# A change to a kernel

A Trainium2 kernel in raw Bass. Each change is traced through the code before it is run; then its result is given, and at the end why.

## The inputs

From the reference program:

~~~python
kernel_name = 'mk_flamingo_gated_d1_seqx_r8_8a0301'
~~~

The reference program's inputs, by name, type and shape:

~~~text
x: float32 [128, 64, 128]
ctx_1024: float32 [128, 64, 128]
g_xattn: float32 [1]
g_ffn: float32 [1]
L0_xattn_W_q: float32 [128, 128]
L0_xattn_b_q: float32 [128]
L0_xattn_W_k: float32 [128, 128]
L0_xattn_b_k: float32 [128]
L0_xattn_W_v: float32 [128, 128]
L0_xattn_b_v: float32 [128]
L0_xattn_W_o: float32 [128, 128]
L0_xattn_b_o: float32 [128]
L0_ffn_w_red: float32 [128, 16]
L0_ffn_wg: float32 [8, 16]
L0_ffn_W1: float32 [8, 128, 256]
L0_ffn_b1: float32 [8, 256]
L0_ffn_W2: float32 [8, 256, 128]
L0_ffn_b2: float32 [8, 128]
~~~

## The kernel

This version passes the check below. Parts that the changes do not touch are left out, as marked.

~~~python
from contextlib import ExitStack
import concourse.bass as bass
from concourse import mybir
ALU = mybir.AluOpType
ACT = mybir.ActivationFunctionType
F32 = mybir.dt.float32
BF16 = mybir.dt.bfloat16
U32 = mybir.dt.uint32
I32 = mybir.dt.int32
AX_X = mybir.AxisListType.X
P = 128
D = 128
H = 16
DK = D // H
S = 64
B = 128
N = B * S
UNIT = P
CU = 4
CT = CU * UNIT
NC_ = N // CT
NU = N // UNIT
# ... lines 23 to 26 left out
EPS = 1e-5
ISC = float(DK) ** -0.5
NE = 8
GD = 16
HID = 256
HH = HID // P
# ... lines 33 to 38 stand in the diff
    with es:
        def sb(name, shape, dt=F32):
            return es.enter_context(nc.sbuf_tensor(name, shape, dt))
        def pb(name, shape, dt=F32):
            return es.enter_context(nc.psum_tensor(name, shape, dt))
        def sem(name):
            return es.enter_context(nc.semaphore(name))
        x_t = x.rearrange("(t two) s d -> (two s) t d", two=2)
        c_t = ctx_in.rearrange("(t two) s d -> (two s) t d", two=2)
        out_rows = out.rearrange("b s d -> (b s) d")
        records = nc.dram_tensor("records", [NT * P, RW], F32, kind="Internal").ap()
        ident = sb("ident", [P, P])
        w16 = sb("w16", [P, 2, G, GH, HR])
        wv = sb("wv", [P, D])
        wo = sb("wo", [P, 2, CJ, D])
        b16 = sb("b16", [P, 2, G])
# ... lines 55 to 61 stand in the diff
        ksum = sb("ksum", [P, 32])
        mhalf = sb("mhalf", [P, CU])
        tri = sb("tri", [P, P], BF16)
# ... lines 65 to 72 stand in the diff
        wred = sb("wred", [P, GD])
        wredT = sb("wredT", [GD, P])
        wgs = sb("wgs", [NE, GD])
        wg2 = sb("wg2", [NE, GD])
        wgn = sb("wgn", [NE, GD])
# ... lines 78 to 84 stand in the diff
        XR = sb("XR", [P, NU, RW])
        X = XR[:, :, 0:D]
        XC = [sb(f"XC{i}", [P, CU, D]) for i in range(2)]
        C = [sb(f"C{i}", [P, CU, D]) for i in range(2)]
        st = sb("st", [P, CU, 6])
# ... lines 90 to 96 stand in the diff
        Q16 = [sb(f"Q16{i}", [P, G, CT]) for i in range(2)]
        qb = sb("qb", [P, G, CT], BF16)
        kT = [sb(f"kT{i}", [P, G, CT]) for i in range(2)]
        kb = sb("kb", [P, G, CT], BF16)
        Kd = [sb(f"Kd{i}", [P, G, GH, CT], BF16) for i in range(2)]
        Qd = [sb(f"Qd{i}", [P, G, GH, CT]) for i in range(2)]
        V = [sb(f"V{i}", [P, CU, H, 32]) for i in range(2)]
        mx = sb("mx", [P, CU, G, GH, HR])
# ... lines 105 to 116 stand in the diff
        w2 = kd0[:, NE * HID:2 * NE * HID].rearrange("p (e m c) -> p e m c", e=NE, m=HH)
        b2r = kd1[:, 0:NE * D].rearrange("p (e c) -> p e c", e=NE)
        qd0 = Qd[0][:, :, :, :].rearrange("p g h t -> p (g h t)")
        rr = [qd0[:, RW * i:RW * i + RW] for i in range(NB)]
        at = RW * NB
        fo = [qd0[:, at + D * i:at + D * i + D] for i in range(NB)]
        at += D * NB
        ft, fx, fxT = ([qd0[:, at + D * (2 * k + i):at + D * (2 * k + i) + D] for i in range(2)] for k in range(3))
        at += 6 * D
        w1s = [qd0[:, at + HID * i:at + HID * i + HID] for i in range(2)]
        at += 2 * HID
        fh = [qd0[:, at + HID * i:at + HID * i + HID].rearrange("p (m t) -> p m t", m=HH) for i in range(2)]
        cmpt = Qd[1][:, 0, 0:2, :].rearrange("p a b -> p (a b)")[:, 0:NT * NE].rearrange("p (t e) -> p t e", e=NE)
        oh = (Qd[1][:, 1, 0, :].bitcast(BF16))[:, 0:NU * NE].rearrange("p (u e) -> p u e", e=NE)
        s2p = [pb(f"s2p{i}", [P, 512]) for i in range(2)]
        s1p = [pb(f"s1p{i}", [P, 512]) for i in range(2)]
        pvp = pb("pvp", [P, 512])
        m0 = pb("m0", [P, 512])
        m1 = pb("m1", [P, 512])
        m2 = pb("m2", [P, 512])
        w_in = sem("w_in")
        memset_done = sem("memset_done")
        x_in = [sem(f"x_in{i}") for i in range(2)]
# ... lines 140 to 153 left out
        xb_ok = sem("xb_ok")
# ... lines 155 to 162 left out
        k_sb = sem("k_sb")
# ... lines 164 to 167 left out
        mx_ok = sem("mx_ok")
        mT_ps = sem("mT_ps")
        s2_ps = sem("s2_ps")
        pt_ok = sem("pt_ok")
        pv_ps = sem("pv_ps")
        rec_ok = sem("rec_ok")
        ot_ok = sem("ot_ok")
        o_ps = sem("o_ps")
        x1_ok = sem("x1_ok")
# ... lines 177 to 181 left out
        wgn_ok = sem("wgn_ok")
        wgT_ok = sem("wgT_ok")
        wc_ok = sem("wc_ok")
        chain = sem("chain")
        pchain = sem("pchain")
        gs1 = sem("gs1")
# ... lines 188 to 193 stand in the diff
        g_lg = sem("g_lg")
        g_lgv = sem("g_lgv")
        diff_ok = sem("diff_ok")
        ex_ok = sem("ex_ok")
        oh_ok = sem("oh_ok")
        cnt_ps = sem("cnt_ps")
# ... lines 200 to 207 left out
        f_w = sem("f_w")
        f_h = sem("f_h")
        f_g = sem("f_g")
        f_o = sem("f_o")
        f_t = sem("f_t")
        f_out = sem("f_out")
# ... lines 214 to 236 stand in the diff
            with eng.Fori(1, NT // NB, 1) as i:
                for q in range(NB):
                    step(NB * i + q, q, 2, True)
            for k in range(NT, NT + 2):
                step(k, k % NB, 3 if k > NT else 2, False)
        block = es.enter_context(nc.Block())
        @block.sync
        def _(sp):
            sp.wait_ge(memset_done, 1)
            sp.dma_start(wq[:, :], W_q).then_inc(w_in, 16)
            sp.dma_start(wk[:, :], W_k).then_inc(w_in, 16)
            sp.dma_start(wv[:, :], W_v).then_inc(w_in, 16)
            for i, b_ in enumerate((b_q, b_k)):
                sp.dma_start(brow[:, i, :, :, 0:DK], b_.rearrange("(o g h d) -> o g h d", o=1, g=G, h=GH)).then_inc(w_in, 16)
            for b in range(2):
                for j in range(CJ):
                    r = 32 * j + HR * b
                    sp.dma_start(wo[r:r + DK, b], W_o.rearrange("(j g d) n -> j d g n", j=CJ, g=4)[j]).then_inc(w_in, 16)
            sp.dma_start(bv[:, :], b_v.rearrange("(o n) -> o n", o=1).to_broadcast([P, D])).then_inc(w_in, 16)
            sp.dma_start(bo[:, :], b_o.rearrange("(o n) -> o n", o=1).to_broadcast([P, D])).then_inc(w_in, 16)
            sp.dma_start(gx[:, :], g_xattn.rearrange("(o n) -> o n", o=1).to_broadcast([P, 1])).then_inc(w_in, 16)
            sp.dma_start(gf[:, :], g_ffn.rearrange("(o n) -> o n", o=1).to_broadcast([P, 1])).then_inc(w_in, 16)
            sp.dma_start(wred[:, :], w_red).then_inc(w_in, 16)
            sp.dma_start(wgs[:, :], wg).then_inc(w_in, 16)
            sp.dma_start(b1s[:, :], b1.rearrange("e (m p) -> (e m) p", m=HH)).then_inc(w_in, 16)
# ... lines 262 to 273 stand in the diff
                        sp.wait_ge(memset_done, 2)
                    if not isinstance(s, int) or s >= 2:
                        sp.wait_ge(s1_ps, 2 * CU * (s - 1))
                    sp.wait_ge(kb_ok, 2 * s + 2)
                    for g in range(G):
# ... lines 279 to 284 stand in the diff
            for e in range(NE):
                sp.dma_start(w2[:, e], W2.rearrange("e (m p) c -> e p m c", m=HH)[e]).then_inc(we_in, 16)
            sp.dma_start(kd1[:, 0:NE * D],
                         b2.rearrange("(o e) c -> o (e c)", o=1).to_broadcast([P, NE * D])).then_inc(we_in, 16)
            sp.wait_ge(rec_out, 16 * NU)
            sp.wait_ge(g_lgv, NC_)
            def load(i, q):
                if not isinstance(i, int):
                    sp.wait_ge(scat[q], (i - q) * (16 // NB))
                sp.dma_start(rr[q], records[bass.ds(P * i, P), :]).then_inc(r_in[q], 16)
            for q in range(NB):
                load(q, q)
            with sp.Fori(1, NT // NB, 1) as k:
                for q in range(NB):
                    load(NB * k + q, q)
            for q in range(NB):
                sp.wait_ge(scat[q], 16 * (NT // NB))
        @block.gpsimd
        def _(pool):
            nc.gpsimd.memset(brow[:, :, :, :, :], 0.0).then_inc(pool_step, 1)
            nc.gpsimd.memset(one[:, :], 1.0)
            nc.gpsimd.memset(mhalf[:, :], -0.5)
# ... lines 307 to 309 left out
            nc.gpsimd.memset(ident[:, :], 0.0).then_inc(pool_step, 1)
            pool.wait_ge(pool_step, 2)
            nc.gpsimd.affine_select(out=ident[:, :], in_=ident[:, :], compare_op=ALU.not_equal, fill=1.0, base=0,
                                    pattern=[[-1, P]], channel_multiplier=1).then_inc(setup_p, 1)
            nc.gpsimd.memset(V[0][:, :, :, :], 0.0)
            nc.gpsimd.memset(V[1][:, :, :, :], 0.0).then_inc(setup_p, 1)
# ... lines 316 to 330 left out
            nc.gpsimd.iota(tile_i[:, :], pattern=[[1, NT]], base=0, channel_multiplier=0)
            nc.gpsimd.iota(token[:, :], pattern=[[P, NU]], base=0, channel_multiplier=1).then_inc(pchain, 1)
# ... lines 333 to 335 left out
            nc.gpsimd.tensor_copy(tile_no[:, :], tile_i[:, :])
            nc.gpsimd.tensor_copy(XR[:, :, R_ID].bitcast(I32), token[:, :])
            nc.gpsimd.memset(blank[:, R_ID:R_ID + 1].bitcast(I32), N).then_inc(pchain, 1)
            pool.wait_ge(pchain, 2)
            pool.dma_start(records.rearrange("(t p) w -> p t w", p=P),
                           blank[:, :].rearrange("p (o w) -> p o w", o=1).to_broadcast([P, NT, RW])).then_inc(fill_ok, 16)
            pool.wait_ge(nrm_ok, 1)
            nc.gpsimd.tensor_tensor(nrm[:, 1:2], nrm[:, 0:1], nrm[:, 3:4], ALU.pow).then_inc(nrm_ok, 1)
            pool.wait_ge(setup_a, 1)
            pool.wait_ge(w_in, 16 * NW)
            nc.gpsimd.tensor_scalar(tgbo[:, :], bo[:, :], tg[:, 0:1], None, ALU.mult).then_inc(pool_step, 1)
            pool.wait_ge(pool_step, 3)
            def norm(c, p):
                pool.wait_ge(stats, c + 1)
                nc.gpsimd.tensor_tensor(rstd[:, :], ve[:, :], mhalf[:, :], ALU.pow).then_inc(rstd_ok, 1)
                pool.wait_ge(rstd_ok, c + 1)
                if not isinstance(c, int) or c >= 1:
                    pool.wait_ge(xT_ps, c)
                settle(pool)
                for u in range(CU):
                    i = nc.gpsimd.tensor_scalar(xn[:, u, :], XC[p][:, u, :],
                                                mv[:, u, 0:1], rstd[:, u:u + 1], ALU.subtract, ALU.mult)
                i.then_inc(xn_ok, 1)
                for u in range(CU):
# ... lines 360 to 377 stand in the diff
            for u in range(NU):
                nc.gpsimd.indirect_dma_start(out=records, out_offset=bass.IndirectOffsetOnAxis(ap=pos[:, u:u + 1], axis=0),
                                             in_=XR[:, u, :], in_offset=None).then_inc(rec_out, 16)
            def scatter(i, q):
                pool.wait_ge(f_out, i + 1)
                settle(pool)
                nc.gpsimd.indirect_dma_start(
                    out=out_rows, out_offset=bass.IndirectOffsetOnAxis(ap=rr[q][:, R_ID:R_ID + 1].bitcast(U32), axis=0),
# ... lines 386 to 391 left out
        def _(act):
# ... lines 393 to 396 left out
            nc.scalar.activation(b16[:, 1, :], m0[:, G:2 * G], ACT.Copy).then_inc(setup_a, 1)
            act.wait_ge(setup_a, 3)
            nc.scalar.activation(tgf[:, :], gf[:, :], ACT.Tanh).then_inc(setup_a, 1)
            def exp(s, u):
                c = s - 2
                for g in range(G):
                    act.wait_ge(s2_ps, 2 * CU * c + 2 * u + g + 1)
                    if u < 2:
                        if not isinstance(s, int) or s >= 3:
                            act.wait_ge(pv_ps, CU * c + u - 1)
                    else:
# ... lines 408 to 416 stand in the diff
                if attend:
                    exp(s, 0)
                if proj:
                    if not isinstance(s, int) or s >= 1:
                        act.wait_ge(kd_in[1 - p], kd_count(s, p))
                    for g, m in enumerate((m0, m1)):
                        act.wait_ge(k_ps, 2 * s + g + 1)
                        nc.scalar.activation(kb[:, g, :], m[:, :], ACT.Identity, bias=b16[:, 1, g:g + 1]).then_inc(kb_ok, 1)
                if attend:
                    for u in range(1, CU):
                        exp(s, u)
                if proj:
                    for g, m in enumerate((m0, m1)):
                        nc.scalar.activation(kT[p][:, g, :], m[:, :], ACT.Identity, bias=b16[:, 1, g:g + 1]).then_inc(k_sb, 1)
                if peak:
                    if isinstance(s, int) and s == 1:
                        act.wait_ge(hm_ok, 3)
                    act.wait_ge(qm_ok, 2 * s)
                    for h in range(GH):
                        a = nc.scalar.activation(Qd[1 - p][:, 1, h, :], Q16[1 - p][:, 1, :], ACT.Copy, scale=hmask[:, h:h + 1])
                    a.then_inc(qd_a, 1)
                if proj:
                    for g, m in enumerate(s1p):
# ... lines 440 to 463 stand in the diff
                    i, p = k - 1, 1 - q % 2
                    e = act.value_load(eid[0:1, bass.ds(i, 1)], min_val=0, max_val=NE - 1)
                    act.wait_ge(f_h, i + 1)
                    if not isinstance(i, int) or i >= 2:
                        act.wait_ge(f_o, i - 1)
                    for m in range(HH):
                        a = nc.scalar.activation(fh[p][:, m, :], s1p[p][:, P * m:P * m + P], ACT.Gelu,
                                                 bias=b1c[:, bass.ds(e, 1), m])
# ... lines 472 to 474 left out
        def _(dve):
# ... lines 476 to 482 left out
            nc.vector.tensor_copy(w16[:, 0, :, :, 0:DK], wq[:, :].rearrange("p (g h d) -> p g h d", g=G, h=GH))
            nc.vector.tensor_copy(w16[:, 1, :, :, 0:DK], wk[:, :].rearrange("p (g h d) -> p g h d", g=G, h=GH)).then_inc(setup_v, 1)
            def stat(c, p):
                dve.wait_ge(x_in[p], 16 * (c // 2) + 16 if isinstance(c, int) else 8 * (c - p) + 16)
                if not isinstance(c, int) or c >= 1:
                    dve.wait_ge(xn_ok, c)
                for u in range(CU):
                    i = nc.vector.bn_stats(st[:, u, :], XC[p][:, u, :])
                i.then_inc(stat_step, 1)
                dve.wait_ge(stat_step, 2 * c + 1)
                settle(dve)
                for u in range(CU):
                    i = nc.vector.bn_aggr(mv[:, u, :], st[:, u, :])
                i.then_inc(stat_step, 1)
                dve.wait_ge(stat_step, 2 * c + 2)
                nc.vector.tensor_scalar_add(ve[:, :], mv[:, :, 1], EPS).then_inc(stats, 1)
            def peak_of(s, u):
                for g in range(G):
                    dve.wait_ge(s1_ps, 2 * CU * (s - 1) + 2 * u + g + 1)
                    if u == 0 and g == 0 and (not isinstance(s, int) or s >= 2):
                        dve.wait_ge(mT_ps, 2 * s - 2)
                    nc.vector.tensor_reduce(mx[:, u, g, :, DK], s1p[g][:, :].rearrange("p (h k) -> p h k", h=GH),
                                            AX_X, ALU.max).then_inc(mx_ok, 1)
            def norm_of(s, u):
                n = CU * (s - 2) + u
                dve.wait_ge(pv_ps, n + 1)
                nc.vector.reciprocal(rec[:, :], pvp[:, CJ * S:2 * CJ * S]).then_inc(rec_ok, 1)
                dve.wait_ge(rec_ok, n + 1)
                if u >= 2 or not isinstance(s, int) or s >= 3:
                    dve.wait_ge(o_ps, n - 1)
                nc.vector.tensor_tensor(OT[u % 2][:, :, :].rearrange("p g q -> p (g q)"), pvp[:, 0:CJ * S], rec[:, :],
                                        ALU.mult).then_inc(ot_ok, 1)
            def x1_of(s, u):
                n = CU * (s - 2) + u
                dve.wait_ge(o_ps, n + 1)
                dve.wait_ge(xb_ok, s - 1)
                xu = X[:, bass.ds(n, 1), :].rearrange("p o d -> p (o d)")
                nc.vector.scalar_tensor_tensor(out=xu, in0=m2[:, 0:D], scalar=tg[:, 0:1], in1=xu,
                                               op0=ALU.mult, op1=ALU.add).then_inc(x1_ok, 1)
            vc = [0]
            def link(i):
                vc[0] += 1
                i.then_inc(chain, 1)
                dve.wait_ge(chain, vc[0])
            nc.vector.memset(nrm[:, 3:4], 0.5)
            link(nc.vector.tensor_tensor(wg2[:, :], wgs[:, :], wgs[:, :], ALU.mult))
            nc.vector.tensor_reduce(nrm[:, 0:1], wg2[:, :], AX_X, ALU.add).then_inc(nrm_ok, 1)
            dve.wait_ge(nrm_ok, 2)
            link(nc.vector.tensor_scalar_max(nrm[:, 2:3], nrm[:, 1:2], 1e-4))
            link(nc.vector.reciprocal(nrm[:, 0:1], nrm[:, 2:3]))
# ... lines 533 to 549 stand in the diff
                    norm_of(s, 1)
                    x1_of(s, 0)
                if peak:
                    peak_of(s, 2)
                    peak_of(s, 3)
                if proj and (not isinstance(s, int) or s + 1 < NC_):
                    stat(s + 1, 1 - p)
                if attend:
                    norm_of(s, 2)
                    x1_of(s, 1)
                if peak:
                    for g, m in enumerate(s1p):
                        dve.wait_ge(mT_ps, 2 * (s - 1) + g + 1)
                        nc.vector.tensor_tensor(Q16[1 - p][:, g, :], Q16[1 - p][:, g, :], m[:, :],
                                                ALU.subtract).then_inc(qm_ok, 1)
                    dve.wait_ge(qm_ok, 2 * s - 1)
                    if isinstance(s, int) and s == 1:
                        dve.wait_ge(hm_ok, 3)
                    for h in range(GH):
                        i = nc.vector.tensor_scalar(Qd[1 - p][:, 0, h, :], Q16[1 - p][:, 0, :], hmask[:, h:h + 1], None, ALU.mult)
                    i.then_inc(qd_v, 1)
                if attend:
                    norm_of(s, 3)
                    x1_of(s, 2)
                if proj:
# ... lines 575 to 578 left out
                if attend:
                    x1_of(s, 3)
                if proj:
                    dve.wait_ge(v_ps, s + 1)
                    if isinstance(s, int) and s < 2:
                        dve.wait_ge(setup_p, 2)
                    for b in range(2):
                        r = slice(S * b, S * b + S)
                        i = nc.vector.tensor_tensor(
                            V[p][r, :, :, HR * b:HR * b + DK],
# ... lines 589 to 620 stand in the diff
            def wide(ap):
# ... lines 622 to 629 stand in the diff
            link(nc.vector.reciprocal(col(3), col(1)))
            link(nc.vector.tensor_tensor(col(4), col(2), col(3), ALU.mult))
            dve.wait_ge(setup_a, 4)
            nc.vector.tensor_scalar(XR[:, :, R_GATE], col(4), tgf[:, 0:1], None, ALU.mult).then_inc(gate_ok, 1)
            link(nc.vector.tensor_tensor(ky, ex, wide(col(2)), ALU.is_equal))
            link(nc.vector.tensor_tensor(ky, ky, per_expert(rank[:, :]), ALU.mult))
            link(nc.vector.tensor_reduce(col(5), ky, AX_X, ALU.max))
            nc.vector.tensor_tensor(oh[:, :, :], ky, wide(col(5)), ALU.is_equal).then_inc(oh_ok, 1)
            dve.wait_ge(cnt_ps, 2)
            nc.vector.tensor_copy(tot, m1[:, :].rearrange("p (u e) -> p u e", e=NE))
            link(nc.vector.tensor_copy(ta, m1[:, :].rearrange("p (u e) -> p u e", e=NE)))
            a, b, k = ta, tb, 1
            while k < NU:
                nc.vector.tensor_copy(b[:, 0:k, :], a[:, 0:k, :])
                link(nc.vector.tensor_tensor(b[:, k:NU, :], a[:, k:NU, :], a[:, 0:NU - k, :], ALU.add))
                a, b, k = b, a, 2 * k
            tl = lambda n: col(6 + n)[:, 0:NE]
            link(nc.vector.tensor_scalar_add(tl(0).bitcast(I32), a[:, NU - 1, :], float(P - 1)))
            link(nc.vector.tensor_single_scalar(tl(1).bitcast(I32), tl(0).bitcast(I32), 7, ALU.arith_shift_right))
            nc.vector.tensor_copy(tl(2), tl(1).bitcast(I32))
            link(nc.vector.tensor_copy(tl(3), tl(1).bitcast(I32)))
            c, d, k = 3, 4, 1
            while k < NE:
                nc.vector.tensor_copy(tl(d)[:, 0:k], tl(c)[:, 0:k])
                link(nc.vector.tensor_tensor(tl(d)[:, k:NE], tl(c)[:, k:NE], tl(c)[:, 0:NE - k], ALU.add))
                c, d, k = d, c, 2 * k
            link(nc.vector.tensor_tensor(tl(5), tl(c), tl(2), ALU.subtract))
            link(nc.vector.tensor_scalar_mul(tl(5), tl(5), float(P)))
            link(nc.vector.tensor_tensor(b, a, tot, ALU.subtract))
            link(nc.vector.tensor_tensor(b, b, per_expert(tl(5)), ALU.add))
            link(nc.vector.tensor_tensor(b, m0[:, :].rearrange("p (u e) -> p u e", e=NE), b, ALU.add))
            link(nc.vector.tensor_tensor(b, b, oh[:, :, :], ALU.mult))
            link(nc.vector.tensor_reduce(col(1), b, AX_X, ALU.add))
            nc.vector.tensor_copy(pos[:, :], col(1)).then_inc(pos_ok, 1)
            link(nc.vector.tensor_tensor(
# ... lines 665 to 668 left out
            nc.vector.tensor_scalar_min(eid[:, :], cnt, float(NE - 1)).then_inc(eid_ok, 1)
            dve.wait_ge(eid_ok, 1)
            dve.wait_ge(we_in, 16 * (2 + NE))
            def ft_norm(i, q):
# ... lines 673 to 679 left out
                nc.vector.tensor_scalar(fx[p], rr[q][:, 0:D], rr[q][:, R_MEAN:R_MEAN + 1], rr[q][:, R_RSTD:R_RSTD + 1],
                                        ALU.subtract, ALU.mult).then_inc(f_xn, 1)
            def ft_copy(i, q):
# ... lines 683 to 686 left out
                nc.vector.tensor_copy(fxT[p], s2p[p][:, 0:P]).then_inc(f_xT, 1)
            def stage(i, q):
# ... lines 689 to 692 left out
                nc.vector.tensor_copy(w1s[p], w1[:, bass.ds(e, 1), :].rearrange("p o h -> p (o h)")).then_inc(f_w, 1)
            def ft_out(i, q):
# ... lines 695 to 697 left out
                nc.vector.tensor_tensor(ft[p], (m0, m1)[p][:, 0:D], b2r[:, bass.ds(e, 1), :].rearrange("p o c -> p (o c)"),
                                        ALU.add).then_inc(f_t, 1)
# ... lines 700 to 702 left out
                nc.vector.scalar_tensor_tensor(out=fo[q], in0=ft[p], scalar=rr[q][:, R_GATE:R_GATE + 1],
                                               in1=rr[q][:, 0:D], op0=ALU.mult, op1=ALU.add).then_inc(f_out, 1)
# ... lines 705 to 725 left out
        def _(pe):
            pe.wait_ge(setup_p, 1)
            pe.wait_ge(w_in, 16 * NW)
            for g in range(2 * G):
                i = nc.tensor.matmul(m0[:, g:g + 1], brow[0:1, g // G, g % G].rearrange("p h r -> p (h r)"), one[0:1, 0:1],
                                     start=(g == 0), stop=True, skip_group_check=True)
            i.then_inc(setup_t, 1)
            nc.tensor.transpose(s1p[0][:, 0:NE * HH], b1s[:, :], ident[0:NE * HH, 0:NE * HH])
            nc.tensor.transpose(m1[0:GD, 0:P], wred[:, :], ident[:, :]).then_inc(setup_t, 1)
            pe.wait_ge(wgn_ok, 1)
            nc.tensor.transpose(m2[0:GD, 0:NE], wgn[:, :], ident[0:NE, 0:NE]).then_inc(setup_t, 1)
            pe.wait_ge(wgT_ok, 2)
            nc.tensor.matmul(pvp[:, 0:NE], wredT[:, :], wgT[:, :], start=True, stop=True).then_inc(setup_t, 1)
# ... lines 739 to 741 left out
            def scores2(s, u, p):
                for g in range(G):
                    n = 2 * CU * (s - 2) + 2 * u + g
                    if u or not isinstance(s, int) or s >= 3:
                        pe.wait_ge(pt_ok, n - 1)
                    if u == 0:
                        pe.wait_ge(qd_a if g else qd_v, s - 1)
                    for b in range(2):
                        t = slice(UNIT * u + S * b, UNIT * u + S * b + S)
                        i = nc.tensor.matmul(s2p[g][S * b:S * b + S, :].rearrange("p (h q) -> p h q", h=GH),
                                             kT[p][:, g, t], Qd[p][:, g, :, t], start=True, stop=True)
                    i.then_inc(s2_ps, 1)
            def scores1(s, u, p):
                for g in range(G):
                    n = 2 * CU * (s - 1) + 2 * u + g
                    if u or not isinstance(s, int) or s >= 2:
                        pe.wait_ge(mx_ok, n - 1)
                    for b in range(2):
                        t = slice(UNIT * u + S * b, UNIT * u + S * b + S)
                        i = nc.tensor.matmul(s1p[g][S * b:S * b + S, :].rearrange("p (h q) -> p h q", h=GH),
                                             qb[:, g, t], Kd[p][:, g, :, t], start=True, stop=True)
                    i.then_inc(s1_ps, 1)
            def values(s, u, p):
                n = CU * (s - 2) + u
                pe.wait_ge(pt_ok, 2 * n + 2)
                if u == 0:
                    pe.wait_ge(v_sb, s - 1)
                if u or not isinstance(s, int) or s >= 3:
                    pe.wait_ge(ot_ok, n)
                for j in range(CJ):
                    nc.tensor.matmul(pvp[32 * j:32 * j + 32, CJ * S:2 * CJ * S], ksum[:, :],
                                     PT[u % 2][:, 4 * j:4 * j + 4, :].rearrange("p h q -> p (h q)"),
                                     start=True, stop=False, skip_group_check=True)
                for g in range(4):
                    for j in range(CJ):
                        i = nc.tensor.matmul(pvp[32 * j:32 * j + 32, S * g:S * g + S], V[p][:, u, 4 * j + g, :],
                                             PT[u % 2][:, 4 * j + g, :], start=False, stop=(g == 3), skip_group_check=True)
                i.then_inc(pv_ps, 1)
            def project_out(s, u):
                n = CU * (s - 2) + u
                pe.wait_ge(ot_ok, n + 1)
                if u or not isinstance(s, int) or s > 2:
                    pe.wait_ge(x1_ok, n)
                for g in range(4):
                    for b in range(2):
# ... lines 787 to 793 stand in the diff
                        pe.wait_ge(v_sb, s)
                    for u in range(CU):
                        i = nc.tensor.transpose(m0[:, UNIT * u:UNIT * u + UNIT], xn[:, u, :], ident[:, :])
                    i.then_inc(xT_ps, 1)
                    pe.wait_ge(c_in[p], 16 * (s // 2) + 16 if isinstance(s, int) else 8 * (s - p) + 16)
                    for u in range(CU):
                        i = nc.tensor.transpose(m1[:, UNIT * u:UNIT * u + UNIT], C[p][:, u, :], ident[:, :])
                    i.then_inc(cT_ps, 1)
                if attend:
                    scores2(s, 0, p)
                if peak:
# ... lines 805 to 807 left out
                if proj:
                    pe.wait_ge(xT_sb, s + 1)
                    pe.wait_ge(cT_sb, s + 1)
                    for g, m in enumerate((m0, m1)):
                        nc.tensor.matmul(m[:, :], w16[:, 1, g].rearrange("p h r -> p (h r)"), cT[:, :], start=True,
                                         stop=True).then_inc(k_ps, 1)
                if attend:
                    scores2(s, 1, p)
                    values(s, 0, p)
                if peak:
                    scores1(s, 1, 1 - p)
                if attend:
# ... lines 820 to 822 left out
                if peak:
                    scores1(s, 2, 1 - p)
                if attend:
                    scores2(s, 3, p)
                if peak:
                    scores1(s, 3, 1 - p)
                if attend:
                    values(s, 2, p)
                    project_out(s, 1)
                if peak:
                    pe.wait_ge(mx_ok, 2 * CU * s)
                    for g, m in enumerate(s1p):
                        for u in range(CU):
                            i = nc.tensor.transpose(m[:, UNIT * u:UNIT * u + UNIT],
                                                    mx[:, u, g].rearrange("p h r -> p (h r)"), ident[:, :])
                        i.then_inc(mT_ps, 1)
                if attend:
                    values(s, 3, p)
                if proj:
                    for g, m in enumerate(s1p):
                        if peak:
# ... lines 844 to 849 stand in the diff
                    pe.wait_ge(k_sb, 2 * s + 2)
                    for u in range(CU):
                        i = nc.tensor.matmul(m0[:, D * u:D * u + D], cT[:, UNIT * u:UNIT * u + UNIT], wv[:, :],
                                             start=(u == 0), stop=(u == CU - 1), skip_group_check=True)
# ... lines 854 to 883 stand in the diff
            pe.wait_ge(eid_ok, 1)
            pe.wait_ge(we_in, 16 * (2 + NE))
            def tstep(k, q, head, tail):
                p = q % 2
                if tail:
                    pe.wait_ge(f_xn, k + 1)
                    if not isinstance(k, int) or k >= 2:
                        pe.wait_ge(f_xT, k - 1)
                    nc.tensor.transpose(s2p[p][:, 0:P], fx[p], ident[:, :]).then_inc(f_tr, 1)
                if head >= 1 and (tail or k == NT):
# ... lines 894 to 896 left out
                    if not isinstance(i, int) or i >= 2:
                        pe.wait_ge(f_g, i - 1)
                    for m in range(HH):
                        j = nc.tensor.matmul(s1p[r][:, P * m:P * m + P], w1s[r][:, P * m:P * m + P], fxT[r],
                                             start=(m == 0), stop=(m == HH - 1), skip_group_check=True)
                    j.then_inc(f_h, 1)
                if head >= 2:
                    i = k - 2
                    e = pe.value_load(eid[0:1, bass.ds(i, 1)], min_val=0, max_val=NE - 1)
                    pe.wait_ge(f_g, i + 1)
                    if not isinstance(i, int) or i >= 2:
                        pe.wait_ge(f_t, i - 1)
                    for m in range(HH):
                        j = nc.tensor.matmul((m0, m1)[p][:, 0:D], fh[p][:, m, :],
                                             w2[:, bass.ds(e, 1), m, :].rearrange("p o c -> p (o c)"),
                                             start=(m == 0), stop=(m == HH - 1))
# ... lines 913 to 932 left out
~~~

## The check

Each version is built for the chip and then run in the instruction-level simulator with its race detector on. The run must end, and the outputs must be finite and agree with the reference within bounds. A version can fail by a data race, a semaphore race, a deadlock, NaN or inf, wrong values, a read of memory that it has not written, or a refusal by the build. The simulator fills memory that was never written with NaN and refuses most reads of bytes that still belong to an earlier tile.

## Change 1, to the kernel above

~~~diff
--- before.py
+++ after.py
@@ -33,6 +33,7 @@
 NT = N // P + NE
 RW = D + 4
 R_RSTD, R_MEAN, R_GATE, R_ID = D, D + 1, D + 2, D + 3
+GL = 2 * D
 NB = 8
 def gated_block(nc, x, ctx_in, g_xattn, g_ffn, W_q, b_q, W_k, b_k, W_v, b_v, W_o, b_o, w_red, wg, W1, b1, W2, b2, out):
     es = ExitStack()
@@ -55,7 +56,6 @@
         hmask = sb("hmask", [P, GH])
         one = sb("one", [1, 1])
         bv = sb("bv", [P, D])
-        bo = sb("bo", [P, D])
         tgbo = sb("tgbo", [P, D])
         gx = sb("gx", [P, 1])
         tg = sb("tg", [P, 1])
@@ -65,8 +65,6 @@
         ones = sb("ones", [P, P], BF16)
         rank = sb("rank", [P, NE])
         tile_no = sb("tile_no", [P, NT])
-        tile_i = sb("tile_i", [P, NT], I32)
-        token = sb("token", [P, NU], I32)
         blank = sb("blank", [P, RW])
         tgf = sb("tgf", [P, 1])
         gf = sb("gf", [P, 1])
@@ -78,7 +76,6 @@
         wgT = sb("wgT", [GD, NE])
         nrm = sb("nrm", [NE, 4])
         wc = sb("wc", [P, NE])
-        b1s = sb("b1s", [NE * HH, P])
         b1c = sb("b1c", [P, NE, HH])
         eid = sb("eid", [P, NT], I32)
         pos = sb("pos", [P, NU], U32)
@@ -90,7 +87,12 @@
         mv = sb("mv", [P, CU, 2])
         ve = sb("ve", [P, CU])
         rstd = sb("rstd", [P, CU])
-        shift = sb("shift", [P, CU])
+        gst = sb("gst", [P, CU, 6])
+        gmv = sb("gmv", [P, CU, 2])
+        gve = sb("gve", [P, CU])
+        grstd = sb("grstd", [P, CU])
+        wmean = sb("wmean", [GD, 2])
+        lg = sb("lg", [P, NU, NE])
         xn = sb("xn", [P, CU, D])
         xT = sb("xT", [P, CT])
         cT = sb("cT", [P, CT])
@@ -105,12 +107,13 @@
         PT = [sb(f"PT{i}", [P, H, S]) for i in range(2)]
         rec = sb("rec", [P, CJ * S])
         OT = [sb(f"OT{i}", [P, CJ, S]) for i in range(2)]
-        lg, ex, ky, ta = (V[0][:, i].rearrange("p h r -> p (h r)").rearrange("p (u e) -> p u e", e=NE) for i in range(CU))
+        ex, ky, ta, _ = (V[0][:, i].rearrange("p h r -> p (h r)").rearrange("p (u e) -> p u e", e=NE) for i in range(CU))
         tb, pf, tot, cmpb = (V[1][:, i].rearrange("p h r -> p (h r)").rearrange("p (u e) -> p u e", e=NE) for i in range(CU))
-        wq, wk = (PT[0][:, 2 * i:2 * i + 2, :].rearrange("p h q -> p (h q)") for i in range(2))
+        wq, wk, bo, b1s = (PT[0][:, 2 * i:2 * i + 2, :].rearrange("p h q -> p (h q)") for i in range(4))
+        b1s = b1s[0:NE * HH, :]
+        tile_i, token = eid, pos[:, :].bitcast(I32)
         brow = PT[1][0:1, 0:2 * P // 32, :].rearrange("p h q -> p (h q)").rearrange("p (i g h r) -> p i g h r", i=2, g=G, h=GH)
         small = PT[0][:, :, :].rearrange("p h q -> p (h q)")
-        gT = [xT, cT]
         kd0 = Kd[0][:, :, :, :].rearrange("p g h t -> p (g h t)").bitcast(F32)
         kd1 = Kd[1][:, :, :, :].rearrange("p g h t -> p (g h t)").bitcast(F32)
         w1 = kd0[:, 0:NE * HID].rearrange("p (e h) -> p e h", e=NE)
@@ -188,6 +191,7 @@
         g_stat = sem("g_stat")
         g_rstd = sem("g_rstd")
         g_xn = sem("g_xn")
+        g_cp = sem("g_cp")
         g_pay = sem("g_pay")
         g_tr = sem("g_tr")
         g_xT = sem("g_xT")
@@ -214,23 +218,19 @@
         scat = [sem(f"scat{i}") for i in range(NB)]
         NW = 5 + 2 * CJ + 3 + 4
         def steps(eng, step):
+            def at(s):
+                step(s, s % 2, s < NC_, 1 <= s <= NC_, 2 <= s <= NC_ + 1, s >= 3)
             for s in range(4):
-                step(s, s % 2, s < NC_, s >= 1, s >= 2)
+                at(s)
             with eng.Fori(2, NC_ // 2 - 1, 1) as i:
                 for p in range(2):
-                    step(2 * i + p, p, True, True, True)
-            for s in range(NC_ - 2, NC_ + 2):
-                step(s, s % 2, s < NC_, s < NC_ + 1, True)
+                    step(2 * i + p, p, True, True, True, True)
+            for s in range(NC_ - 2, NC_ + 3):
+                at(s)
         def settle(eng):
             eng.sem_inc(passed, 1)
         def kd_count(s, p):
             return 256 * ((s + 1) // 2) if isinstance(s, int) else 128 * (s + p)
-        def pairs(eng, step):
-            for p in range(2):
-                step(p, p)
-            with eng.Fori(1, NC_ // 2, 1) as i:
-                for p in range(2):
-                    step(2 * i + p, p)
         def tiles(eng, step):
             for k in range(NB):
                 step(k, k, min(k, 2), True)
@@ -262,12 +262,10 @@
             for c in range(2):
                 sp.dma_start(XC[c][:, :, :], x_t[:, CU * c:CU * c + CU]).then_inc(x_in[c], 16)
                 sp.dma_start(C[c][:, :, :], c_t[:, CU * c:CU * c + CU]).then_inc(c_in[c], 16)
-            def step(s, p, proj, peak, attend):
+            def step(s, p, proj, peak, attend, gate):
                 if not isinstance(s, int) or s + 2 < NC_:
                     sp.wait_ge(cT_ps, s + 1)
                     cu = bass.ds(CU * (s + 2), CU)
-                    sp.wait_ge(xb_ok, s + 1)
-                    sp.dma_start(XC[p][:, :, :], x_t[:, cu]).then_inc(x_in[p], 16)
                     sp.dma_start(C[p][:, :, :], c_t[:, cu]).then_inc(c_in[p], 16)
                 if proj:
                     if isinstance(s, int) and s == 0:
@@ -279,6 +277,12 @@
                         for h in range(GH):
                             r = slice(HR * h, HR * h + DK)
                             sp.dma_start(Kd[p][r, g, h, :], kb[r, g, :]).then_inc(kd_in[p], 16)
+                if not isinstance(s, int) or s + 2 < NC_:
+                    sp.wait_ge(xb_ok, s + 1)
+                    if gate:
+                        sp.wait_ge(g_tr, s - 2)
+                    settle(sp)
+                    sp.dma_start(XC[p][:, :, :], x_t[:, cu]).then_inc(x_in[p], 16)
             steps(sp, step)
             sp.wait_ge(s1_ps, 2 * NU)
             sp.dma_start(w1[:, :, :], W1.rearrange("e c h -> c e h")).then_inc(we_in, 16)
@@ -360,18 +364,23 @@
                     i = nc.gpsimd.tensor_tensor(X[:, bass.ds(CU * c + u, 1), :].rearrange("p o d -> p (o d)"),
                                                 XC[p][:, u, :], tgbo[:, :], ALU.add)
                 i.then_inc(xb_ok, 1)
-            pairs(pool, norm)
-            def gate_norm(c, p):
+            norm(0, 0)
+            def gate_norm(c):
                 pool.wait_ge(g_stat, c + 1)
-                nc.gpsimd.tensor_tensor(rstd[:, :], ve[:, :], mhalf[:, :], ALU.pow).then_inc(g_rstd, 1)
+                nc.gpsimd.tensor_tensor(grstd[:, :], gve[:, :], mhalf[:, :], ALU.pow).then_inc(g_rstd, 1)
                 pool.wait_ge(g_rstd, c + 1)
-                nc.gpsimd.tensor_tensor(shift[:, :], mv[:, :, 0], rstd[:, :], ALU.mult)
-                nc.gpsimd.tensor_copy(XR[:, bass.ds(CU * c, CU), R_MEAN], mv[:, :, 0])
-                nc.gpsimd.tensor_copy(XR[:, bass.ds(CU * c, CU), R_RSTD], rstd[:, :]).then_inc(g_pay, 1)
-                pool.wait_ge(g_pay, 2 * c + 1)
                 settle(pool)
-                nc.gpsimd.tensor_scalar(shift[:, :], shift[:, :], -1.0, None, ALU.mult).then_inc(g_pay, 1)
-            pairs(pool, gate_norm)
+                nc.gpsimd.tensor_copy(XR[:, bass.ds(CU * c, CU), R_MEAN], gmv[:, :, 0])
+                nc.gpsimd.tensor_copy(XR[:, bass.ds(CU * c, CU), R_RSTD], grstd[:, :]).then_inc(g_pay, 1)
+            def step(s, p, proj, peak, attend, gate):
+                if gate:
+                    pool.wait_ge(x1_ok, CU * (s - 2))
+                    settle(pool)
+                    nc.gpsimd.tensor_copy(XC[p][:, :, :], X[:, bass.ds(CU * (s - 3), CU), :]).then_inc(g_cp, 1)
+                    gate_norm(s - 3)
+                if proj and (not isinstance(s, int) or s + 1 < NC_):
+                    norm(s + 1, 1 - p)
+            steps(pool, step)
             pool.wait_ge(fill_ok, 16)
             pool.wait_ge(pos_ok, 1)
             pool.wait_ge(gate_ok, 1)
@@ -408,9 +417,11 @@
                         act.wait_ge(pv_ps, CU * c + u - 1)
                     nc.scalar.activation(PT[u % 2][:, GH * g:GH * g + GH, :], s2p[g][:, :].rearrange("p (h q) -> p h q", h=GH),
                                          ACT.Exp).then_inc(pt_ok, 1)
-            def step(s, p, proj, peak, attend):
+            def step(s, p, proj, peak, attend, gate):
                 if proj:
                     act.wait_ge(xT_ps, s + 1)
+                    if not isinstance(s, int) or s >= 4:
+                        act.wait_ge(g_lg, s - 3)
                     nc.scalar.activation(xT[:, :], m0[:, :], ACT.Copy).then_inc(xT_sb, 1)
                     act.wait_ge(cT_ps, s + 1)
                     nc.scalar.activation(cT[:, :], m1[:, :], ACT.Copy).then_inc(cT_sb, 1)
@@ -440,24 +451,12 @@
                         act.wait_ge(q_ps, 2 * s + g + 1)
                         nc.scalar.activation(Q16[p][:, g, :], m[:, :], ACT.Identity, bias=b16[:, 0, g:g + 1],
                                              scale=ISC).then_inc(q_sb, 1)
+                if gate:
+                    act.wait_ge(g_tr, s - 2)
+                    nc.scalar.activation(xT[:, :], m1[:, :], ACT.Copy).then_inc(g_xT, 1)
             steps(act, step)
-            def gate_xn(c, p):
-                act.wait_ge(g_pay, 2 * c + 2)
-                if not isinstance(c, int) or c >= 1:
-                    act.wait_ge(g_tr, c)
-                for u in range(CU):
-                    i = nc.scalar.activation(xn[:, u, :], X[:, bass.ds(CU * c + u, 1), :].rearrange("p o d -> p (o d)"),
-                                             ACT.Identity, bias=shift[:, u:u + 1], scale=rstd[:, u:u + 1])
-                i.then_inc(g_xn, 1)
-            def gate_copy(c, p):
-                gate_xn(c, p)
-                act.wait_ge(g_tr, c + 1)
-                if not isinstance(c, int) or c >= 2:
-                    act.wait_ge(g_lg, c - 1)
-                nc.scalar.activation(gT[p][:, :], s2p[p][:, :], ACT.Copy).then_inc(g_xT, 1)
-            pairs(act, gate_copy)
             act.wait_ge(diff_ok, 1)
-            nc.scalar.activation(ex, lg, ACT.Exp).then_inc(ex_ok, 1)
+            nc.scalar.activation(ex, lg[:, :, :], ACT.Exp).then_inc(ex_ok, 1)
             act.wait_ge(eid_ok, 1)
             def tstep(k, q, head, tail):
                 if head >= 1 and (tail or k == NT):
@@ -533,17 +532,43 @@
             nc.vector.tensor_scalar(wgn[:, :], wgs[:, :], nrm[:, 0:1], None, ALU.mult).then_inc(wgn_ok, 1)
             dve.wait_ge(setup_t, 2)
             nc.vector.tensor_copy(b1c[:, :, :].rearrange("p e m -> p (e m)"), s1p[0][:, 0:NE * HH])
-            nc.vector.tensor_copy(wredT[:, :], m1[0:GD, 0:P]).then_inc(wgT_ok, 1)
+            link(nc.vector.tensor_copy(wredT[:, :], m1[0:GD, 0:P]))
+            link(nc.vector.tensor_reduce(wmean[:, 0:1], wredT[:, :], AX_X, ALU.add))
+            link(nc.vector.tensor_scalar_mul(wmean[:, 1:2], wmean[:, 0:1], 1.0 / D))
+            nc.vector.tensor_scalar(wredT[:, :], wredT[:, :], wmean[:, 1:2], None, ALU.subtract).then_inc(wgT_ok, 1)
             dve.wait_ge(setup_t, 3)
             nc.vector.tensor_copy(wgT[:, :], m2[0:GD, 0:NE]).then_inc(wgT_ok, 1)
             dve.wait_ge(setup_t, 4)
             nc.vector.tensor_copy(wc[:, :], pvp[:, 0:NE]).then_inc(wc_ok, 1)
+            def gate_stat(c):
+                dve.wait_ge(x1_ok, CU * c + CU)
+                if not isinstance(c, int) or c >= 1:
+                    dve.wait_ge(g_pay, c)
+                settle(dve)
+                for u in range(CU):
+                    i = nc.vector.bn_stats(gst[:, u, :], X[:, bass.ds(CU * c + u, 1), :].rearrange("p o d -> p (o d)"))
+                i.then_inc(gs1, 1)
+                dve.wait_ge(gs1, 2 * c + 1)
+                settle(dve)
+                for u in range(CU):
+                    i = nc.vector.bn_aggr(gmv[:, u, :], gst[:, u, :])
+                i.then_inc(gs1, 1)
+                dve.wait_ge(gs1, 2 * c + 2)
+                nc.vector.tensor_scalar_add(gve[:, :], gmv[:, :, 1], EPS).then_inc(g_stat, 1)
+            def gate_keep(c):
+                dve.wait_ge(g_lg, c + 1)
+                dve.wait_ge(g_pay, c + 1)
+                cu = bass.ds(CU * c, CU)
+                nc.vector.tensor_tensor(lg[:, cu, :], m2[:, GL:GL + CU * NE].rearrange("p (u e) -> p u e", e=NE),
+                                        XR[:, cu, R_RSTD:R_RSTD + 1].to_broadcast([P, CU, NE]), ALU.mult).then_inc(g_lgv, 1)
             stat(0, 0)
-            def step(s, p, proj, peak, attend):
+            def step(s, p, proj, peak, attend, gate):
                 if peak:
                     peak_of(s, 0)
                 if attend:
                     norm_of(s, 0)
+                if gate:
+                    gate_stat(s - 3)
                 if peak:
                     peak_of(s, 1)
                 if attend:
@@ -589,32 +614,9 @@
                             m0[r, :].rearrange("p (u h d) -> p u h d", u=CU, h=H),
                             bv[r, :].rearrange("p (o h d) -> p o h d", o=1, h=H).to_broadcast([S, CU, H, DK]), ALU.add)
                     i.then_inc(v_sb, 1)
+                if gate:
+                    gate_keep(s - 3)
             steps(dve, step)
-            def gate_stat(c, p):
-                if not isinstance(c, int) or c >= 1:
-                    dve.wait_ge(g_xn, c)
-                else:
-                    dve.wait_ge(x1_ok, NU)
-                for u in range(CU):
-                    i = nc.vector.bn_stats(st[:, u, :], X[:, bass.ds(CU * c + u, 1), :].rearrange("p o d -> p (o d)"))
-                i.then_inc(gs1, 1)
-                dve.wait_ge(gs1, 2 * c + 1)
-                settle(dve)
-                for u in range(CU):
-                    i = nc.vector.bn_aggr(mv[:, u, :], st[:, u, :])
-                i.then_inc(gs1, 1)
-                dve.wait_ge(gs1, 2 * c + 2)
-                nc.vector.tensor_scalar_add(ve[:, :], mv[:, :, 1], EPS).then_inc(g_stat, 1)
-            def gate_keep(c, p):
-                dve.wait_ge(g_lg, c + 1)
-                nc.vector.tensor_copy(lg[:, bass.ds(CU * c, CU), :],
-                                      s1p[p][:, 0:CU * NE].rearrange("p (u e) -> p u e", e=NE)).then_inc(g_lgv, 1)
-            def gate(c, p):
-                gate_stat(c, p)
-                if not isinstance(c, int) or c >= 1:
-                    gate_keep(c - 1, 1 - p)
-            pairs(dve, gate)
-            gate_keep(NC_ - 1, 1)
             dve.wait_ge(g_lgv, NC_)
             def col(a, n=1):
                 return small[:, a * NU:a * NU + n * NU]
@@ -622,8 +624,8 @@
                 return ap.rearrange("p (u o) -> p u o", o=1).to_broadcast([P, NU, NE])
             def per_expert(ap):
                 return ap.rearrange("p (o e) -> p o e", o=1).to_broadcast([P, NU, NE])
-            link(nc.vector.tensor_reduce(col(0), lg, AX_X, ALU.max))
-            nc.vector.tensor_tensor(lg, lg, wide(col(0)), ALU.subtract).then_inc(diff_ok, 1)
+            link(nc.vector.tensor_reduce(col(0), lg[:, :, :], AX_X, ALU.max))
+            nc.vector.tensor_tensor(lg[:, :, :], lg[:, :, :], wide(col(0)), ALU.subtract).then_inc(diff_ok, 1)
             dve.wait_ge(ex_ok, 1)
             nc.vector.tensor_reduce(col(1), ex, AX_X, ALU.add)
             link(nc.vector.tensor_reduce(col(2), ex, AX_X, ALU.max))
@@ -787,7 +789,7 @@
                         i = nc.tensor.matmul(m2[S * b:S * b + S, 0:D], OT[u % 2][:, g, :], wo[:, b, g, :],
                                              start=(g == 0), stop=(g == 3), skip_group_check=True)
                 i.then_inc(o_ps, 1)
-            def step(s, p, proj, peak, attend):
+            def step(s, p, proj, peak, attend, gate):
                 if proj:
                     pe.wait_ge(xn_ok, s + 1)
                     if not isinstance(s, int) or s >= 1:
@@ -844,6 +846,13 @@
                             pe.wait_ge(qm_ok, 2 * (s - 1) + g + 1)
                         nc.tensor.matmul(m[:, :], w16[:, 0, g].rearrange("p h r -> p (h r)"), xT[:, :], start=True,
                                          stop=True).then_inc(q_ps, 1)
+                if gate:
+                    if proj:
+                        pe.wait_ge(k_sb, 2 * s + 2)
+                    pe.wait_ge(g_cp, s - 2)
+                    for u in range(CU):
+                        i = nc.tensor.transpose(m1[:, UNIT * u:UNIT * u + UNIT], XC[p][:, u, :], ident[:, :])
+                    i.then_inc(g_tr, 1)
                 if attend:
                     project_out(s, 2)
                 if proj:
@@ -854,30 +863,15 @@
                     i.then_inc(v_ps, 1)
                 if attend:
                     project_out(s, 3)
+                if gate:
+                    pe.wait_ge(g_xT, s - 2)
+                    if not isinstance(s, int) or s >= 4:
+                        pe.wait_ge(g_lgv, s - 3)
+                    for u in range(CU):
+                        i = nc.tensor.matmul(m2[:, GL + NE * u:GL + NE * u + NE], xT[:, UNIT * u:UNIT * u + UNIT], wc[:, :],
+                                             start=True, stop=True, skip_group_check=True)
+                    i.then_inc(g_lg, 1)
             steps(pe, step)
-            def gate_logits(c, p):
-                pe.wait_ge(g_xT, c + 1)
-                if isinstance(c, int) and c < 2:
-                    pe.wait_ge(mx_ok, 2 * NU)
-                else:
-                    pe.wait_ge(g_lgv, c - 1)
-                for u in range(CU):
-                    i = nc.tensor.matmul(s1p[p][:, NE * u:NE * u + NE], gT[p][:, UNIT * u:UNIT * u + UNIT], wc[:, :],
-                                         start=(u == 0), stop=(u == CU - 1), skip_group_check=True)
-                i.then_inc(g_lg, 1)
-            def gate_tr(c, p):
-                pe.wait_ge(g_xn, c + 1)
-                if isinstance(c, int) and c < 2:
-                    pe.wait_ge(pt_ok, 2 * NU)
-                else:
-                    pe.wait_ge(g_xT, c - 1)
-                for u in range(CU):
-                    i = nc.tensor.transpose(s2p[p][:, UNIT * u:UNIT * u + UNIT], xn[:, u, :], ident[:, :])
-                i.then_inc(g_tr, 1)
-                if not isinstance(c, int) or c >= 1:
-                    gate_logits(c - 1, 1 - p)
-            pairs(pe, gate_tr)
-            gate_logits(NC_ - 1, 1)
             pe.wait_ge(oh_ok, 1)
             nc.tensor.matmul(m0[:, :], tri[:, :], oh[:, :, :].rearrange("p u e -> p (u e)"), start=True, stop=True).then_inc(cnt_ps, 1)
             nc.tensor.matmul(m1[:, :], ones[:, :], oh[:, :, :].rearrange("p u e -> p (u e)"), start=True, stop=True).then_inc(cnt_ps, 1)
~~~

### Trace

1. The diff, in order.
- Adds `GL = 256`. Removes `bo`, `tile_i`, `token`, `b1s`, `shift`, `gT`; adds `gst`, `gmv`, `gve`, `grstd`, `wmean`, `lg`.
- `bo` and `b1s` become views of PT[0], `tile_i` of `eid`, `token` of `pos`. `ex`, `ky`, `ta` move one slot in V[0].
- Adds semaphore `g_cp`. `steps` gains `gate` and a step 18; `pairs` goes.
- SP: the XC reload moves behind the Kd DMAs and waits on `g_tr`.
- Pool: `norm` is interleaved; a gate copy of X goes into XC[p]; one `g_pay` per chunk.
- ACT: m1 is copied to xT under `g_xT`, with a `g_lg` wait.
- DVE: wredT is centered; `gate_stat` and `gate_keep` sit inside the step.
- PE: transposes XC[p] into m1; logits go to m2 columns 256 to 287.

2. Does SBUF still fit? Bytes per partition:
- Constants and small tensors up to `pos`: 11124.
- XR 33792, XC and C 8192, the old statistics 160, the new ones 168, lg 2048: running total 55484.
- xn, xT, cT 6144; Q16, qb, kT, kb 20480: 82108.
- Kd 32768, Qd 65536, V 16384, mx 4096, PT 8192, rec and OT 3072: 212156.

This uses G=2, GH=8, HR=16 and CJ=4, inferred from the printed uses since lines 23 to 26 are left out. The Trainium skill's SBUF page gives about 208 KiB usable, which is 212992. Rounding the small tensors to 32 bytes adds about 300. It fits, narrowly.

3. Are the PT[0] views overwritten early? The four views take heads 0 to 7. `b1s` is 16 partitions by 128, read by a PE transpose in setup. `bo` is read by Pool for `tgbo` before `norm(0)`. The first `exp` waits `s2_ps`, which follows PE's setup and its `xn_ok` waits. Both reads precede the overwrite. `tile_i` and `token` are copied out by Pool before its `norm` work, while DVE writes `pos` and `eid` only after the last gate chunk.

4. Is the algebra right? The logit is rstd * sum_d (x_d - mean) W[d], which equals rstd * sum_d x_d (W[d] - average W). `wredT` is [16,128], so the free-axis sum times 1/D is that average. The copy, reduction and scaling are each closed by `link`, and the in-place subtract increments `wgT_ok`. The product then gives a centered `wc`. Multiplying by R_RSTD in `gate_keep` completes it.

5. Step ranges: NC_=16. Static 0 to 3, loop i=2..6 gives s=4..13, then static 14..18. Gate chunk s-3 covers 0..15. Attend ends at 17 and peak at 16. `norm(0)` plus `norm(s+1)` for s=0..14 covers 16 chunks.

6. XC reuse. At s=3 Pool waits `x1_ok` 4 and copies X chunk 0 into XC[1]; `norm(3)` read XC[1] at Pool step 2. SP waits `xb_ok` 4 and `g_tr` 1 before loading chunk 5. At s=8 it waits `g_tr` 6 before loading chunk 10. From s=14 there is no reload, so is the copy at s=16 ordered after PE's transposes at s=14? It waits `x1_ok` 56, which needs `o_ps` 56 from PE step 15, behind those transposes. At s=18, `x1_ok` 64 follows PE step 17. XC is ordered.

7. Can the new waits form a cycle? DVE at s=4 waits `g_pay` 1 from Pool step 3, which needs `x1_ok` 4 and `g_stat` 1, both earlier on DVE. PE's `g_cp` s-2 needs x1 of DVE step s-1 and Pool step s-1. SP step s waits PE step s only after its own Kd DMAs, and the chunk it loads is first needed at DVE step s+1. At s=18 only the gate work runs: `g_stat`, `g_cp`, `g_tr`, `g_xT`, `g_lg` reach 16, and `g_lgv` meets the final NC_ wait. No cycle appears.

8. xT and m1. PE writes gate transposes to m1 after `k_sb` 2s+2, so ACT's reads are over. ACT overwrites xT after `g_tr`, behind the q matmuls that read xT. The next xT write waits `g_lg` s-3 for s>=4: at s=4 this is 1, the logits of step 3. PE waits `g_xT` s-2 before the next cT transposes into m1. Closed.

9. Gate statistics. `gst` is separated by the `gs1` waits. `gmv` and `gve` are rewritten after `g_pay` c, when Pool has read them. `grstd` is protected by the same chain, and `gate_keep` waits `g_pay` c+1 for R_RSTD. Its operands are one PSUM and one SBUF, legal for VectorE.

10. m2 now has two users in one 2 KiB bank: the projection in columns 0:128 and logits in 256:288. Which waits separate them? In PE step 3, `project_out(3, 3)` raises `o_ps` to 8. DVE's `x1_of(3, 3)` waits `o_ps` 8 and reads `m2[:, 0:D]`. PE next executes `pe.wait_ge(g_xT, s - 2)`, value 1, and, because s=3, no `g_lgv` wait. `g_xT` 1 comes from ACT after `g_tr` 1, and those transposes precede `project_out(3, 2)`. Nothing there depends on `x1_of(3, 3)`. PE may write m2 columns 256 onward while DVE reads columns 0:128.

11. Does a later trip close it? At s=8 PE waits `g_lgv` 5, produced by `gate_keep(4)` at DVE step 7, before any `x1_of(8, ...)`. The matching `x1_ok` wait occurs only in the next step's `project_out`. So steps 3 to 17 all leave the pair unordered. The Trainium skill's PSUM page says a TensorE write and a VectorE read of one bank and quadrant collide even at disjoint columns, and that guarding must be by bank. Both accesses span all four quadrants.

12. The opposite pair: `gate_keep` at step s reads m2, and `project_out(s+1, 0)` writes it. The latter waits `ot_ok` from `norm_of(s+1, 0)`, after `gate_keep` on DVE, so that pair is ordered. Logit matmuls with start=True clear bits in the bank, but the projection groups have ended, so values stay right.

13. Tail: `lg` is its own tensor, and `ex` in V[0] is written after `diff_ok`, behind the last V reads. m0 and m1 are free by `oh_ok`.

14. The one fault found is the unordered m2 bank use, first reachable at s=3, with short matmuls issued right after the projection that DVE is about to read. Everything else is ordered by bytes. The forecast is a PSUM bank conflict; the residual doubt is whether the detector judges m2 by bank or by bytes, since the columns are disjoint.

Verdict before the run: it fails with a data race (chance of passing: 42 in 100).

### Result

The version failed with a data race.

~~~text
RaceCondition: Single-core race (core 0)
WRITE(XC1) without proper synchronization with prior op READ(XC1) which is Pool instruction #73, but this WRITE is only synchronized with Pool instructions through #68.
Prior Instruction I-510 :  PL TensorTensor out=[dt.float32@XR_set+1584:[[8448, 128], [1, 128]]] in=[dt.float32@XC1_set:[[512, 128], [1, 128]], dt.float32@tgbo_set:[[128, 128], [1, 128]]] op=AluOpType.add 
Current Instruction I-516 :  PL TensorCopy out=[dt.float32@XC1_set:[[512, 128], [1, 512]]] in=[dt.float32@XR_set:[[8448, 128], [132, 4], [1, 128]]]  update:S[g_cp]++1
~~~

## Trying a fix

Destination offset 1584 is 12 * 132, so I-510, Pool #73, is the u = 0 add of `norm(3, 1)`; it reads XC1. I-516 is the gate copy at s = 3, synchronized only through Pool #68. Its `pool.wait_ge(x1_ok, CU * (s - 2))` reaches back only to old chunks: `x1_of` waits `xb_ok` s - 1, while `norm(s)` raises it to s + 1. Program order does not supply the completion wait. The change's `nc.gpsimd.tensor_copy(XC[p]...` set it off. Waiting on `xb_ok` just before that overwrite covers all four adds; its value must stop at NC_, since only 16 norms run. Separately, logits need `x1_ok` before sharing m2's bank, as steps 10 and 11 found; that missing ordering is mended too.

~~~diff
--- before.py
+++ after.py
@@ -375,4 +375,5 @@
             def step(s, p, proj, peak, attend, gate):
                 if gate:
+                    pool.wait_ge(xb_ok, min(s + 1, NC_) if isinstance(s, int) else s + 1)
                     pool.wait_ge(x1_ok, CU * (s - 2))
                     settle(pool)
@@ -865,4 +866,6 @@
                     project_out(s, 3)
                 if gate:
+                    if attend:
+                        pe.wait_ge(x1_ok, CU * (s - 1))
                     pe.wait_ge(g_xT, s - 2)
                     if not isinstance(s, int) or s >= 4:
~~~

The Pool wait covers the adds of `norm(s)` before XC[p] is overwritten, and is capped at 16 in the tail. `norm(s)` ran one Pool step earlier, so no cycle arises. The PE wait follows `project_out(s, 3)`, exactly what `x1_of(s, 3)` needs, and is absent at s = 18; its largest value is 64. SBUF use is unchanged. The remaining risk is a later race hidden by this early stop, or one resting on omitted lines. Chance of passing: 80 in 100.

The patched version passed the check.

The patched version passed, so the Pool hunk cures the reported race; it was not run on a chip. At s = 16 to 18 the capped wait is already met. The PE hunk was not tested alone and is not proven; logits can no longer overlap `x1_of(s, 3)`. In the cause, "`x1_of` waits `xb_ok` s - 1" is one too high for the calls awaited at step s: they ran at s - 1 and waited s - 2.

## Why change 1 failed

The deciding rule comes from the message: the checker does not accept Pool program order for this write after a read. Before the change no Pool instruction wrote XC. Its only writer was SP's DMA, and each reload waited `xb_ok` s + 1, which follows the adds.

On a chip this pair appears harmless. Both instructions start at partition 0, and the skill's GPSIMD page has each core finish its share before starting the next, so the same core reads and then writes each partition. This was not run on a chip.

The trace in hindsight. The verdict, a data race, was right. The cause forecast in steps 10, 11 and 14 was wrong: it rested on m2, while the message names XC1.

Step 6 decided it wrongly. "XC is ordered" is false: the step noted that `norm(3)` read XC[1], but named no wait that covers those reads before the copy at s = 3. Step 14's "Everything else is ordered by bytes" fails for the same reason.

Step 2's "11124" should be 11220, so its total is 212252, still below 212992.

Step 7's "SP step s waits PE step s only after its own Kd DMAs" is false as written: SP's step opens with `sp.wait_ge(cT_ps, s + 1)`, which PE step s raises. Of its waits on PE, only the new `g_tr` wait comes after the Kd DMAs. The `cT_ps` wait was there before the change, and the patched version, which keeps it, ran to its end.

The m2 bank overlap is not settled by these results, since no run reported it. By the PSUM page it would be a real hazard. The patched version lacks it: the logits stay in m2, but behind `pe.wait_ge(x1_ok, CU * (s - 1))`.

To carry over. When a Pool instruction newly overwrites a buffer that an earlier Pool instruction reads, check that a wait or an explicit drain covers the last of those reads. A wait on another engine's progress covers them only if its own chain reaches an increment that the last of those reads, or a later Pool compute instruction or drain, raises.
